# A change to a kernel

A Trainium2 kernel in Tile. Each change is traced through the code before it is run; then its result is given, and at the end why.

## The inputs

From the reference program:

~~~python
kernel_name = 'mk_conv_attn_hybrid_d2_conv_nhwc256_8cb289'
~~~

The reference program's inputs, by name, type and shape:

~~~text
x: float32 [8, 32, 32, 256]
L0_conv_conv_w: float32 [3, 3, 256, 192]
L0_conv_conv_b: float32 [192]
L0_conv_qkv_w: float32 [256, 192]
L0_conv_qkv_b: float32 [192]
L0_conv_attn_w: float32 [64, 64]
L0_conv_attn_b: float32 [64]
L0_conv_key_rel_w: float32 [63, 8]
L0_conv_key_rel_h: float32 [63, 8]
L1_attn_W_q: float32 [256, 128]
L1_attn_W_k: float32 [256, 128]
L1_attn_W_v: float32 [256, 128]
L1_attn_W_o: float32 [128, 256]
L1_attn_b_o: float32 [256]
L1_ffn_Wr: float32 [256, 8]
L1_ffn_br: float32 [8]
L1_ffn_W1: float32 [8, 256, 512]
L1_ffn_b1: float32 [8, 512]
L1_ffn_W2: float32 [8, 512, 256]
L1_ffn_b2: float32 [8, 256]
L1_ffn_gamma: float32 [256]
L1_ffn_beta: float32 [256]
~~~

## The kernel

This version passes the check below. Parts that the changes do not touch are left out, as marked.

~~~python
import math
from contextlib import ExitStack
from itertools import chain
import concourse.bass as bass
import concourse.tile as tile
from concourse import mybir
from concourse._compat import with_exitstack
from concourse.masks import make_identity
FP = mybir.dt.float32
I32 = mybir.dt.int32
AF = mybir.ActivationFunctionType
ALU = mybir.AluOpType
AX = mybir.AxisListType
PSUM = bass.MemoryType.PSUM
P = 128
B, HH, WW, C = 8, 32, 32, 256
S = HH * WW
NT = S // P
KC = C // P
NH, DH, DK = 8, 8, 64
HG = 4
NG = NH // HG
CO = C - DK
U = 128
E, F = 8, 512
NF = F // P
TOPK = 2
IB = 256
NIB = IB // P
GSIZE = 8
# ... lines 31 to 57 left out
):
# ... lines 59 to 61 left out
    const = ctx.enter_context(tc.tile_pool(name="const", bufs=1))
    keep = ctx.enter_context(tc.tile_pool(name="keep", bufs=1))
    mv2 = keep.tile([P, B, NT, 2], FP, tag="mv2", name="mv2")
    meanT = keep.tile([P, KC, B], FP, tag="meanT", name="meanT")
    dram = ctx.enter_context(tc.tile_pool(name="dram", bufs=1, space=bass.MemoryType.DRAM))
    Td = [dram.tile([P, NT, C], FP, tag=f"Td{b}", name=f"Td{b}") for b in range(B)]
    ident = const.tile([P, P], FP, tag="ident", name="ident")
    make_identity(nc, ident)
    ones = const.tile([P, P], FP, tag="ones", name="ones")
    nc.gpsimd.memset(ones, 1.0)
    def layer_stats(st, mv, n, eps):
        for i in range(n):
            nc.vector.bn_aggr(mv[:, i, :], st[:, i : i + 1, :])
        rs = mv[:, 0:n, 1:2]
        nc.vector.tensor_scalar(rs, rs, eps, None, ALU.add)
        nc.scalar.activation(rs, rs, AF.Sqrt)
        nc.vector.reciprocal(rs, rs)
    with ExitStack() as ph:
        wp = ph.enter_context(tc.tile_pool(name="wp", bufs=1))
        work = ph.enter_context(tc.tile_pool(name="work", bufs=1))
        drw = ph.enter_context(tc.tile_pool(name="drw", bufs=1, space=bass.MemoryType.DRAM))
        ps_lg = ph.enter_context(tc.tile_pool(name="ps_lg", bufs=2, space=PSUM))
        ps_st = ph.enter_context(tc.tile_pool(name="ps_st", bufs=3, space=PSUM))
        ps_po = ph.enter_context(tc.tile_pool(name="ps_po", bufs=1, space=PSUM))
        def load_image(b):
            t = work.tile([P, NT, C], FP, tag="T", name="T", bufs=2)
            eng = nc.gpsimd if b else nc.sync
            eng.dma_start(
                out=t.rearrange("p (r j) c -> p r j c", j=4), in_=xt[b].rearrange("(r p j) c -> p r j c", p=P, j=4)
            )
            return t
        T = {0: load_image(0)}
        def lg_tile(name):
            return ps_lg.tile([P, 2, 512], FP, tag="lg", name=name)
        def po_tile(name):
            return ps_po.tile([P, 512], FP, tag="po", name=name)
        def st_tile(name):
            return ps_st.tile([P, 512], FP, tag="st", name=name)
        raws = []
        for n, table in (("h", key_rel_h), ("w", key_rel_w)):
            raw = wp.tile([table.shape[0], DH], FP, tag=f"raw{n}", name=f"raw{n}")
            nc.scalar.dma_start(out=raw, in_=table)
            raws.append((n, raw))
        qkvw = wp.tile([P, KC, 3 * DK], FP, tag="qkvw", name="qkvw")
        nc.scalar.dma_start(out=qkvw, in_=qkv_w.rearrange("(k p) o -> p k o", p=P))
        kqb = wp.tile([P, 1], FP, tag="kqb", name="kqb")
        nc.sync.dma_start(out=kqb, in_=qkv_b[0 : 2 * DK].rearrange("(p o) -> p o", o=1))
        kqs = wp.tile([P, 1], FP, tag="kqs", name="kqs")
        nc.gpsimd.memset(kqs[0:DK, :], 1.0)
        nc.gpsimd.memset(kqs[DK : 2 * DK, :], DH**-0.5)
        kqbs = wp.tile([P, 1], FP, tag="kqbs", name="kqbs")
        nc.vector.tensor_tensor(kqbs, kqb, kqs, ALU.mult)
        vb = wp.tile([P, DK], FP, tag="vb", name="vb")
        nc.sync.dma_start(out=vb, in_=qkv_b[2 * DK :].partition_broadcast(P))
        l0b = wp.tile([P, 1, C], FP, tag="l0b", name="l0b")
        nc.sync.dma_start(out=l0b[:, 0, 0:CO], in_=conv_b.partition_broadcast(P))
        nc.sync.dma_start(out=l0b[:, 0, CO:C], in_=attn_b.partition_broadcast(P))
        taps = work.tile([P, 4096], FP, tag="F", name="taps", bufs=3)[:, 0 : 9 * KC * CO]
# ... lines 120 to 122 left out
        aw = wp.tile([DK, DK], FP, tag="aw", name="aw")
        nc.sync.dma_start(out=aw, in_=attn_w)
        wqkv1 = wp.tile([P, 3, KC, U], FP, tag="wqkv1", name="wqkv1")
        for i, w in enumerate((w_q, w_k, w_v)):
            nc.sync.dma_start(out=wqkv1[:, i], in_=w.rearrange("(k p) u -> p k u", p=P))
        wo = wp.tile([U, C], FP, tag="wo", name="wo")
        nc.sync.dma_start(out=wo, in_=w_o)
        bo = wp.tile([P, 1, C], FP, tag="bo", name="bo")
        nc.sync.dma_start(out=bo[:, 0, :], in_=b_o.partition_broadcast(P))
        gsel = wp.tile([P, P // GSIZE], FP, tag="gsel", name="gsel")
        nc.vector.tensor_reduce(gsel, ident.rearrange("p (g d) -> p g d", d=GSIZE), AX.X, ALU.add)
        gavg = wp.tile([P, P // GSIZE, GSIZE], FP, tag="gavg", name="gavg")
# ... lines 135 to 138 left out
        esel = wp.tile([P, 32], FP, tag="esel", name="esel")
        nc.vector.tensor_reduce(esel, ident.rearrange("p (c r) -> p r c", r=32), AX.X, ALU.add)
        hsel = wp.tile([P, HG], FP, tag="hsel", name="hsel")
        nc.vector.tensor_reduce(hsel, esel.rearrange("p (h d) -> p h d", d=DH), AX.X, ALU.add)
        mcols = []
        for i in range(2):
            mc = wp.tile([P, 4, 68], FP, tag=f"mcol{i}", name=f"mcol{i}")
            nc.gpsimd.memset(mc, 0.0)
            mcols.append(mc)
        tab = wp.tile([P, 1], FP, tag="tab", name="tab")
        vall = wp.tile([P, NT, (NH - 1) * (DH + 1) + 32], FP, tag="vall", name="vall")
        nc.gpsimd.memset(vall, 1.0)
        vown = vall[:, :, 0 : NH * (DH + 1)].rearrange("p t (h d) -> p t h d", d=DH + 1)
        NV, NQ = 6, WW // 4
        gdif = wp.tile([P, NV, KC, HH + 2, NQ], FP, tag="gdif", name="gdif")
        nc.gpsimd.memset(gdif, 0.0)
        gflat = gdif.rearrange("p v k h w -> p v k (h w)")
        def pt_tile(name):
            return work.tile([P, 2048], FP, tag="pt", name=name, bufs=4)
        def f_tile(name):
            return work.tile([P, 2, 4, 512], FP, tag="F", name=name, bufs=3)
        def tables():
            rel = []
            for n, raw in raws:
                M = raw.shape[0]
                rep = work.tile([P, 2048], FP, tag="pt", name=f"rep{n}", bufs=4)[0:M, 0:P].rearrange(
# ... lines 165 to 169 left out
                if n == "h":
                    bd = work.tile([P, 2048], FP, tag="pt", name="bdh", bufs=4)[:, 0 : M * HG]
                    bd = bd.rearrange("p (m h) -> p m h", h=HG)
                else:
                    bd = wp.tile([P, M, HG], FP, tag="bdw", name="bdw")
# ... lines 175 to 179 left out
            def half_w(rows, m, k):
                return bdw[rows, (m + 16 * k) * HG : (m + 16 * k + 16) * HG]
            NM = 48
            reld = wp.tile([P, NM, 16, HG], FP, tag="reld", name="reld")
            def reld_steps():
                nc.gpsimd.tensor_copy(reld4[:, :, 0, :], bdh[:, 0:NM, :])
                for j in range(1, 16):
                    eng = nc.vector if j % 2 else nc.gpsimd
                    eng.tensor_tensor(reld4[:, :, j, :], bdh[:, j : j + NM, :], bdh[:, 0:NM, :], ALU.subtract)
            reld4 = reld
            reld = reld.rearrange("p m j h -> p m (j h)")
            def half_h(rows, m, k):
                return reld[rows, m + 16 * k, :]
            return half_w, half_h, reld_steps
        def key_patterns():
            KM = []
            oh = wp.tile([P, 16 + DH], FP, tag="oh", name="oh")
            nc.vector.tensor_copy(oh[:, 0:1], esel[:, 0:1])
            nc.vector.tensor_tensor(oh[:, 1:16], esel[:, 1:16], esel[:, 0:1].to_broadcast([P, 15]), ALU.add)
            nc.vector.tensor_copy(oh[:, 16:24], esel[:, 24:32])
            for i in range(NG):
                km = wp.tile([P, 2, 4, P], FP, tag=f"km{i}", name=f"km{i}")
                for a in range(2):
                    kv = km[:, a].rearrange("p g (y x) -> p g y x", y=8)
                    for g in range(4):
                        nc.gpsimd.tensor_copy(kv[:, g], oh[:, 0:16].unsqueeze(1).to_broadcast([P, 8, 16]))
                        nc.gpsimd.tensor_tensor(
                            kv[:, g], kv[:, g], oh[:, 16:24].unsqueeze(2).to_broadcast([P, 8, 16]), ALU.add
                        )
                KM.append(km)
            return KM
        convw = wp.tile([P, NV, 3, KC * CO], FP, tag="convw", name="convw")
        def conv_weights(taps):
            taps = taps.rearrange("p (a b n) -> p b a n", a=3, b=3)
            w0, w1, w2 = (taps[:, i] for i in range(3))
            cw = [convw[:, v] for v in range(NV)]
            nc.scalar.mul(cw[4], w0, 0.25)
            nc.scalar.copy(cw[5], w2)
            nc.vector.tensor_tensor(cw[1], w0, w2, ALU.add)
            yield
            nc.vector.tensor_tensor(cw[0], cw[1], w1, ALU.add)
            nc.scalar.mul(cw[0], cw[0], -1.0 / 6)
            yield
            nc.vector.tensor_tensor(cw[1], cw[1], w1, ALU.subtract)
            nc.scalar.mul(cw[1], cw[1], -1.0 / 6)
            yield
            nc.vector.scalar_tensor_tensor(cw[3], w2, 4.0, w0, ALU.mult, ALU.add)
            yield
            nc.vector.scalar_tensor_tensor(cw[2], w1, 2.0, cw[3], ALU.mult, ALU.add)
            nc.scalar.mul(cw[2], cw[2], 1.0 / 24)
            yield
            nc.vector.scalar_tensor_tensor(cw[3], w1, -2.0, cw[3], ALU.mult, ALU.add)
            nc.scalar.mul(cw[3], cw[3], 1.0 / 24)
            yield
        def norm_steps(b, held):
            xT = pt_tile("xT").rearrange("p (k s) -> p k s", k=KC)
            st = work.tile([P, KC, 2, 6], FP, tag="gst", name="gst", bufs=2)
            mv = work.tile([P, KC, 2], FP, tag="gmv", name="gmv", bufs=2)
            for kc in range(KC):
                tp = lg_tile("tpx").rearrange("p q (j t) -> p (q j) t", j=4)
                for t in range(NT):
                    nc.tensor.transpose(tp[:, t, :], T[b][:, t, kc * P : (kc + 1) * P], ident)
                nc.vector.tensor_copy(xT[:, kc, :], tp.rearrange("p t k -> p (t k)"))
                for q in range(2):
                    nc.vector.bn_stats(st[:, kc, q, :], xT[:, kc, q * 512 : (q + 1) * 512])
                yield True
                nc.vector.bn_aggr(mv[:, kc, :], st[:, kc].rearrange("p q s -> p (q s)"))
            nc.gpsimd.tensor_tensor(T[b], T[b], l0b.to_broadcast([P, NT, C]), ALU.add)
            mean, var = mv[:, :, 0:1], mv[:, :, 1:2]
            pm = st_tile("pm")
            nc.tensor.matmul(pm[:, 0:KC], lhsT=gavg, rhs=mv[:, :, 0], start=True, stop=True)
            gm = work.tile([P, KC, 1], FP, tag="gm", name="gm", bufs=2)
            nc.vector.tensor_copy(gm[:, :, 0], pm[:, 0:KC])
            dm = work.tile([P, KC, 1], FP, tag="dm", name="dm", bufs=2)
            nc.vector.tensor_tensor(dm, mean, gm, ALU.subtract)
            nc.vector.tensor_tensor(dm, dm, dm, ALU.mult)
            nc.vector.tensor_tensor(dm, dm, var, ALU.add)
            yield True
            pv = st_tile("pv")
            nc.tensor.matmul(pv[:, 0:KC], lhsT=gavg, rhs=dm[:, :, 0], start=True, stop=True)
            gr = work.tile([P, KC], FP, tag="gr", name="gr", bufs=2)
            nc.vector.tensor_scalar(gr, pv[:, 0:KC], 1e-5, None, ALU.add)
            nc.scalar.activation(gr, gr, AF.Sqrt)
            nc.vector.reciprocal(gr, gr)
            xn = f_tile("x").rearrange("p a e s -> p (a e s)")[:, 0 : KC * S]
            xn = xn.rearrange("p (k a c j x) -> p k a c j x", k=KC, a=2, j=4, x=16)
            for kc in range(KC):
                for a in range(2):
                    nc.vector.tensor_scalar(
                        xn[:, kc, a],
                        xT[:, kc, a * 512 : (a + 1) * 512].rearrange("p (j x c) -> p c j x", j=4, x=16),
                        gm[:, kc, :],
                        gr[:, kc : kc + 1],
                        ALU.subtract,
                        ALU.mult,
                    )
            held["xn"] = xn
        def by_fours(xn):
            two = nc.vector.tensor_tensor
            def stt(out, one, factor, two):
                for a in range(2):
                    nc.vector.scalar_tensor_tensor(out[:, a], one[:, a], factor, two[:, a], ALU.mult, ALU.add)
            for part in range(2):
                for kc in range(KC):
                    d1, d2, d3, d4 = (xn[:, kc, :, :, j].rearrange("p a c x -> p a x c") for j in range(4))
                    v = [gdif[:, i, kc, 1 : HH + 1, :].rearrange("p (a x) c -> p a x c", a=2) for i in range(NV)]
                    if part == 0:
                        stt(v[2], d2, -4.0, d4)
                        yield
                        stt(v[3], d1, -4.0, d3)
                        yield
                        two(v[4], d4, d2, ALU.subtract)
                        two(v[5], d3, d1, ALU.subtract)
                        yield
                        two(v[0], v[2], v[3], ALU.add)
                        two(v[1], v[2], v[3], ALU.subtract)
                        yield
                        continue
                    stt(v[2], v[5], 2.0, v[4])
                    yield
                    stt(v[3], v[5], -2.0, v[4])
                    yield
                    stt(v[4], d2, -4.0, v[4])
                    yield
                    stt(v[4][:, :, :, 1:NQ], d4[:, :, :, 0 : NQ - 1], 4.0, v[4][:, :, :, 1:NQ])
                    yield
                    nc.vector.tensor_scalar(v[5], v[5], -4.0, None, ALU.mult)
                    two(v[5], v[5], d3, ALU.subtract)
                    two(v[5][:, :, :, 0 : NQ - 1], v[5][:, :, :, 0 : NQ - 1], d1[:, :, :, 1:NQ], ALU.add)
                    yield
        def input_steps(b, held):
            xn = held["xn"].rearrange("p k a c j x -> p k (a c j x)")
            kq = work.tile([P, S], FP, tag="kq", name="kq")
            pv = st_tile("pvv").rearrange("p (j c) -> p j c", c=DK)
            for q in range(2):
# ... lines 315 to 335 left out
                for j in range(4 * q, 4 * q + 4):
                    for kc in range(KC):
                        nc.tensor.matmul(
                            pv[:, j, :],
                            lhsT=xn[:, kc, j * P : (j + 1) * P],
                            rhs=qkvw[:, kc, 2 * DK : 3 * DK],
                            start=kc == 0,
                            stop=kc == KC - 1,
                        )
                    if j + 1 < NT:
                        yield 0.43, 0
            for g in range(NG):
                for a in range(2):
                    for hl in range(HG):
                        r = 32 * ((hl + 2 * a) % HG) + 16
                        h = g * HG + hl
                        nc.sync.dma_start(
                            out=KM[g][r : r + DH, a].rearrange("p e k -> p (e k)"),
                            in_=kq[h * DH : (h + 1) * DH, a * 512 : (a + 1) * 512],
                        )
            nc.vector.tensor_tensor(
                vown[:, :, :, 0:DH],
                pv.rearrange("p j (h d) -> p j h d", d=DH),
                vb.rearrange("p (h d) -> p h d", d=DH).unsqueeze(1).to_broadcast([P, NT, NH, DH]),
                ALU.add,
            )
            yield 0.43, 2
            kqv = kq.rearrange("p (x y) -> p x y", y=WW)
            rh = [work.tile([P, S], FP, tag="rh", name="rh", bufs=2) for _ in range(NG)]
            rw = f_tile("rw").rearrange("p a e s -> p (a e s)")
            rw = [rw[:, g * S : (g + 1) * S] for g in range(NG)]
            rwd = [drw.tile([P, S], FP, tag="rwd", name="rwd", bufs=2 * NG) for _ in range(NG)]
            rwq = work.tile([P, NT, NG, P], FP, tag="rwq", name="rwq")
            held.update(kq=kq, rh=rh, rwd=rwd, rwq=rwq)
            for which in range(2):
                for half in range(2):
                    prs = lg_tile("prel")
                    for i in range(16):
                        a = half * 16 + i
                        for g in range(NG):
                            rows = slice(DK + 32 * g, DK + 32 * g + 32)
                            dst = prs[:, g, i * 32 : (i + 1) * 32]
                            if which == 0:
                                table, mov, m = half_w, kqv[rows, :, a], WW - 1 - a
                            else:
                                table, mov, m = half_h, kqv[rows, a, :], HH - 1 - a
                            for k in range(2):
# ... lines 383 to 385 left out
                        if i == 7:
                            yield 1.4, 4 - which * half
                    for g in range(NG):
                        if which == 0:
                            dst = rw[g].rearrange("p (x y) -> p y x", y=WW)[:, half * 16 : half * 16 + 16, :]
                            src = prs[:, g, :].rearrange("p (y x) -> p y x", x=HH)
                        else:
                            dst, src = rh[g][:, half * 512 : (half + 1) * 512], prs[:, g, :]
                        if g == 0:
                            nc.vector.tensor_copy(dst, src)
                        else:
                            nc.scalar.copy(dst, src)
                    if which == 0 and half == 1:
                        for g in range(NG):
                            nc.sync.dma_start(out=rwd[g], in_=rw[g])
                    yield 1.4, 4 - which * half
            for t2 in range(NT // 2):
                tp = st_tile("tpw").rearrange("p (t g c) -> p t g c", t=2, g=NG)
# ... lines 404 to 407 left out
                if t2 % 2:
                    nc.vector.tensor_copy(rwq[:, t2 * 2 : t2 * 2 + 2], tp)
                else:
                    nc.scalar.copy(rwq[:, t2 * 2 : t2 * 2 + 2], tp)
                yield 0.43, 0
            held["units"] = [Unit(0, kq, rh, rwd)]
        def conv_steps(b, place):
            n = 3 * KC
            for r in range(2):
                four = T[b][:, 4 * r : 4 * r + 4, 0:CO]
                for pair in range(3):
                    pc = place[0]("pc")[:, 0 : 2 * CO].rearrange("p (v o) -> p v o", v=2)
                    for v in range(2):
                        for i in range(n):
                            dy, kc = divmod(i, KC)
                            at = (16 * r + dy) * NQ
                            nc.tensor.matmul(
                                pc[:, v, :],
                                lhsT=gflat[:, 2 * pair + v, kc, at : at + P],
                                rhs=convw[:, 2 * pair + v, dy, kc * CO : (kc + 1) * CO],
                                start=i == 0,
                                stop=i == n - 1,
                            )
                            if v and i == n - 1:
                                m = work.tile([P, 2, CO], FP, tag="m", name="m", bufs=2)
                                nc.scalar.copy(m, pc)
                                add = nc.gpsimd.tensor_tensor
                                if pair == 2:
                                    add(four[:, 0:4:3], four[:, 0:4:3], m, ALU.add)
                                else:
                                    sd = work.tile([P, 2, CO], FP, tag="sd", name="sd")
                                    add(sd[:, 0], m[:, 0], m[:, 1], ALU.add)
                                    add(sd[:, 1], m[:, 0], m[:, 1], ALU.subtract)
                                    if pair:
                                        nc.scalar.mul(sd[:, 1], sd[:, 1], 2.0)
                                    add(four[:, 0:2], four[:, 0:2], sd, ALU.add)
                                    if pair:
                                        nc.scalar.mul(m, sd, 4.0)
                                        sd = m
                                    add(four[:, 2:4], four[:, 2:4], sd, ALU.add)
                            yield
        class Unit:
            def __init__(self, n, kq, rh, rwd):
                self.g, self.half = divmod(n, 2)
                g, cols = self.g, slice(self.half * 512, self.half * 512 + 512)
                self.rh = rh[g][:, cols]
                self.F = f_tile("F")
                for a in range(2):
                    for hl in range(HG):
                        r = 32 * ((hl + 2 * a) % HG)
                        h = g * HG + hl
                        nc.sync.dma_start(
                            out=self.F[r : r + 16, a],
                            in_=rh[g][a * 64 + hl : a * 64 + 64 : HG, cols].unsqueeze(1).to_broadcast([16, 4, 512]),
                        )
                        nc.sync.dma_start(
                            out=self.F[r + 16 : r + 24, a],
                            in_=kq[DK + h * DH : DK + (h + 1) * DH, cols].unsqueeze(1).to_broadcast([DH, 4, 512]),
                        )
                for a in range(2):
                    for hl in range(HG):
                        r = 32 * ((hl + 2 * a) % HG)
                        nc.sync.dma_start(
                            out=self.F[r + 24 : r + 32, a],
                            in_=rwd[g].rearrange("(e j h) s -> h j e s", e=4, h=HG)[hl, :, :, cols],
                        )
                self.mx = work.tile([P, 4, HG], FP, tag="mx", name="mx", bufs=2)
                self.pts = {}
                self.po = None
            def score(self, n, rwq):
                i, hl = divmod(n, HG)
                if hl == 0:
                    self.my = work.tile([P, WW, HG], FP, tag="my", name="my", bufs=2)
                my = self.my
                lg = lg_tile("lg")
                for a in range(2):
                    r = 32 * ((hl + 2 * a) % HG)
                    nc.tensor.matmul(
                        lg[:, a, :],
# ... lines 487 to 491 left out
                nc.vector.tensor_reduce(
                    my[:, :, hl], lg.rearrange("p a (y x) -> p y a x", y=WW), AX.XY, ALU.max
                )
                if hl == HG - 1:
                    nc.vector.tensor_tensor(
                        my, my, rwq[:, self.half * 4 + i, self.g].rearrange("p (y h) -> p y h", h=HG), ALU.add
                    )
                    nc.vector.tensor_reduce(self.mx[:, i, :], my.rearrange("p y h -> p h y"), AX.X, ALU.max)
            def fold(self, n):
                mc = mcols[n % 2]
                for c in (0, 64):
                    nc.vector.tensor_scalar(mc[:, :, c : c + HG], self.mx, -1.0, None, ALU.mult)
                pm = st_tile("pmx")
                for i in range(4):
                    nc.tensor.transpose(pm[0:68, i * P : (i + 1) * P], mc[:, i, :], ident)
                mb = work.tile([P, 512], FP, tag="mb", name="mb")
                nc.vector.tensor_tensor(mb[0:68], pm[0:68], self.rh[0:68], ALU.add)
                F = self.F
                for a, r, c in ((0, slice(0, P, 32), slice(0, 4)), (1, slice(64, P, 32), slice(64, 66)), (1, slice(0, 64, 32), slice(66, 68))):
                    k = c.stop - c.start
                    nc.sync.dma_start(out=F[r, a], in_=mb[c].unsqueeze(1).to_broadcast([k, 4, 512]))
# ... lines 513 to 528 left out
            def gather(self, j, parts):
# ... lines 530 to 541 left out
                if parts[-1] == 3:
                    pt = self.pts.pop(j)
                    if j == NT - 1:
                        self.close()
                        if self.g == NG - 1 and self.half:
                            nc.scalar.activation(tab, pt[:, 3, 0:1], AF.Sqrt)
            def close(self):
                self.os = work.tile([P, 512], FP, tag="os", name="os")
                nc.scalar.copy(
                    self.os.rearrange("p (j t) -> p j t", j=4), self.po.rearrange("p (t j) -> p j t", j=4)
                )
            def settle(self, at):
# ... lines 554 to 557 left out
                rc = work.tile([P, 4, HG, 1], FP, tag="rc", name="rc", bufs=2)
                nc.vector.reciprocal(rc, pav[:, :, :, DH : DH + 1])
                nc.vector.tensor_tensor(
                    at[:, self.half * 4 : self.half * 4 + 4, self.g * 32 : self.g * 32 + 32].rearrange(
                        "p i (h d) -> p i h d", d=DH
                    ),
                    pav[:, :, :, 0:DH],
                    rc.to_broadcast([P, 4, HG, DH]),
                    ALU.mult,
                )
        NU = 2 * NG
        LAG = 2
        def conv_layer_attention(b, units, kq, rh, rwd, rwq, conv, early, ahead, more):
            at = work.tile([P, NT, DK], FP, tag="at", name="at")
            units.append(Unit(1, kq, rh, rwd))
            left = conv.left
            lead = NT + LAG
            first = min(left, 3 * KC)
            conv.run(first)
            left -= first
            for s in range(NU * NT + lead + 2):
                u, j = divmod(s, NT)
                w, k = divmod(s - lead, NT)
                g, l = divmod(s - lead - 1, NT)
                score, weigh, gather = u < NU, 0 <= w < NU, 0 <= g < NU
                if score:
                    units[u].score(2 * j, rwq)
                    if weigh:
                        units[w].weigh(k, (1,), st_tile)
                        units[w].weigh(k, (3,), st_tile)
                    if gather and l:
                        units[g].gather(l, (0, 1))
                    units[u].score(2 * j + 1, rwq)
                    if weigh:
                        units[w].weigh(k, (0,), st_tile)
                        units[w].weigh(k, (2,), st_tile)
                    if gather:
                        units[g].gather(l, (2, 3) if l else (0, 1, 2, 3))
                else:
                    if weigh:
                        units[w].weigh(k, (0,), st_tile)
                        units[w].weigh(k, (2,), st_tile)
                        units[w].weigh(k, (1, 3), lg_tile)
                    if gather:
                        units[g].gather(l, (0, 1, 2, 3))
                if g == NU:
                    more(KC, 0)
                if 0 <= g and g <= NU and l == 0 and g > 0:
                    units[g - 1].settle(at)
                if g == NU:
                    more(NT // 2, 0)
                if not weigh:
                    todo = -(-left // (lead - s))
                    conv.run(todo)
                    left -= todo
                if s == 5:
                    early()
                if s > NU * NT:
                    next(ahead, None)
                if s % NT == 0 and 0 < u <= NU:
                    units[u - 1].fold(u - 1)
                if s % NT == 0 and 0 < u < NU - 1:
                    units.append(Unit(u + 1, kq, rh, rwd))
            aT = pt_tile("aT")[0:DK, 0:S]
            for q in range(2):
                tp = st_tile("tpa").rearrange("p (j t) -> p j t", j=4)
                for j in range(4):
                    nc.tensor.transpose(tp[0:DK, j, :], at[:, q * 4 + j, :], ident)
                dst, src = aT[:, q * 512 : (q + 1) * 512], tp[0:DK].rearrange("p j t -> p (j t)")
                if q == 0:
                    nc.vector.tensor_copy(dst, src)
                else:
                    nc.scalar.copy(dst, src)
            more(KC, 0)
            pp = st_tile("pp").rearrange("p (t c) -> p t c", c=DK)
            for t in range(NT):
                nc.tensor.matmul(pp[:, t, :], lhsT=aT[:, t * P : (t + 1) * P], rhs=aw, start=True, stop=True)
            nc.vector.tensor_tensor(T[b][:, :, CO:C], pp, T[b][:, :, CO:C], ALU.add)
            more(0, 4)
        def attention_layer(b, fill, whole):
            st = work.tile([P, NT, 6], FP, tag="lst", name="lst")
            mv = work.tile([P, NT, 2], FP, tag="lmv", name="lmv")
# ... lines 640 to 645 left out
            for q in range(2):
                tps = [st_tile("tpn").rearrange("p (j t) -> p j t", j=4) for _ in range(KC)]
                for j in range(4):
                    t = q * 4 + j
                    n = work.tile([P, C], FP, tag="n", name="n", bufs=2)
# ... lines 651 to 695 left out
            rs = work.tile([P, NT, 1], FP, tag="rs", name="rs")
            rc = work.tile([P, NT, 1], FP, tag="rc1", name="rc1")
            pts = {}
            st2 = work.tile([P, NT, 6], FP, tag="lst", name="lst2")
            def scores(i):
# ... lines 701 to 710 left out
                nm = work.tile([P, 1], FP, tag="nm", name="nm", bufs=4)
# ... lines 712 to 727 left out
            def gather(ib):
                po = po_tile("po1")
                pt = pts.pop(ib)
                for jc in range(NT):
                    nc.tensor.matmul(
                        po[:, 0:IB], lhsT=v1[:, jc, :], rhs=pt[:, jc, :], start=jc == 0, stop=jc == NT - 1
                    )
                os = work.tile([P, 512], FP, tag="os", name="os1")[:, 0:IB]
                nc.scalar.copy(os, po[:, 0:IB])
                two = slice(ib * NIB, ib * NIB + NIB)
                nc.vector.reciprocal(rc[:, two], rs[:, two])
                return os
            def project(ib, os):
                pa = st_tile("pa1").rearrange("p (i c) -> p i c", c=C)
                for i in range(NIB):
                    nc.tensor.matmul(pa[:, i, :], lhsT=os[:, i * P : (i + 1) * P], rhs=wo, start=True, stop=True)
                for i in range(NIB):
                    t = ib * NIB + i
                    tt = T[b][:, t, :]
                    nc.vector.scalar_tensor_tensor(tt, pa[:, i, :], rc[:, t, :], tt, ALU.mult, ALU.add)
                    nc.vector.bn_stats(st2[:, t, :], tt)
                    nc.vector.bn_aggr(mv2[:, b, t, :], st2[:, t : t + 1, :])
# ... lines 750 to 772 left out
            mr = work.tile([P, NT], FP, tag="mr", name="mr")
            nc.vector.tensor_tensor(mr, m[:, :, 0], m[:, :, 1], ALU.mult)
            acc = work.tile([P, C], FP, tag="n", name="acc", bufs=2)
            if b + 1 < B:
                part = work.tile([P, C], FP, tag="n", name="part", bufs=2)
# ... lines 778 to 788 left out
        def token_mean(b, acc, mr):
            pmt = st_tile("pmt")
            for kc in range(KC):
                nc.tensor.matmul(
                    pmt[:, kc : kc + 1], lhsT=acc[:, kc * P : (kc + 1) * P], rhs=ones[:, 0:1], start=True, stop=True
                )
            nc.tensor.matmul(pmt[:, KC : KC + NT], lhsT=ones, rhs=mr, start=True, stop=True)
            mrs = work.tile([P, 1], FP, tag="mrs", name="mrs")
            nc.vector.tensor_reduce(mrs, pmt[:, KC : KC + NT], AX.X, ALU.add)
            nc.vector.tensor_scalar(meanT[:, :, b], pmt[:, 0:KC], mrs, 1.0 / S, ALU.subtract, ALU.mult)
        class Conv:
            def __init__(self, b):
                self.place = [po_tile]
                self.steps = conv_steps(b, self.place)
                self.left = 2 * NV * 3 * KC if b < B else 0
            def run(self, n):
                n = min(n, self.left)
                for _ in range(n):
                    next(self.steps)
                self.left -= n
            def whole(self):
                self.run(self.left % (6 * KC))
        with tc.manual_schedule(engines={mybir.EngineType.PE, mybir.EngineType.DVE}):
            held = {}
            half_w, half_h, reld_steps = tables()
            for _ in norm_steps(0, held):
                pass
            KM = key_patterns()
            steps = input_steps(0, held)
            for _ in range(4 + NT):
                next(steps)
            reld_steps()
            other = chain(by_fours(held["xn"]), conv_weights(taps))
            for _ in steps:
                for _ in range(3):
                    next(other, None)
            for _ in other:
                pass
        with tc.manual_schedule(engines={mybir.EngineType.PE}):
            conv = Conv(0)
            means = []
            for b in range(B):
# ... lines 831 to 833 left out
                def early():
                    if means:
                        token_mean(*means.pop())
                def ahead():
                    yield from norm_steps(b + 1, held)
                now, held = held, {}
                conv.place[0] = st_tile
                steps = iter(()) if last else input_steps(b + 1, held)
                following = Conv(b + 1)
                def more(n, products):
                    for _ in range(n):
                        next(steps, None)
                    if products and not last:
                        for _ in by_fours(held["xn"]):
                            pass
                    following.run(products)
# ... lines 850 to 858 left out
                def fill(us):
                    while us > 0:
                        took, products = next(steps, (None, None))
                        if took is None:
                            break
                        us -= took
                        conv.run(products)
# ... lines 866 to 869 left out
    small = ctx.enter_context(tc.tile_pool(name="small", bufs=1))
    fw = ctx.enter_context(tc.tile_pool(name="fw", bufs=2))
    work = ctx.enter_context(tc.tile_pool(name="fwork", bufs=2))
    ps_t = ctx.enter_context(tc.tile_pool(name="ps_t", bufs=2, space=PSUM))
    ps_h = ctx.enter_context(tc.tile_pool(name="ps_h", bufs=3, space=PSUM))
    ps_y = ctx.enter_context(tc.tile_pool(name="ps_y", bufs=3, space=PSUM))
    wr = small.tile([P, KC, E], FP, tag="wr", name="wr")
    nc.sync.dma_start(out=wr, in_=w_r.rearrange("(k p) e -> p k e", p=P))
    br = small.tile([B, E], FP, tag="br", name="br")
    nc.sync.dma_start(out=br, in_=b_r.partition_broadcast(B))
    b1sb = small.tile([E, F], FP, tag="b1sb", name="b1sb")
    nc.sync.dma_start(out=b1sb, in_=b1)
    b2sb = small.tile([E, C], FP, tag="b2sb", name="b2sb")
    nc.sync.dma_start(out=b2sb, in_=b2)
    gam = small.tile([P, C], FP, tag="gam", name="gam")
    nc.sync.dma_start(out=gam, in_=gamma.partition_broadcast(P))
    bet = small.tile([P, 1, C], FP, tag="bet", name="bet")
    nc.sync.dma_start(out=bet[:, 0, :], in_=beta.partition_broadcast(P))
    iota_i = small.tile([B, E], I32, tag="iota_i", name="iota_i")
    nc.gpsimd.iota(iota_i, pattern=[[1, E]], base=0, channel_multiplier=0)
    iota = small.tile([B, E], FP, tag="iota", name="iota")
    nc.vector.tensor_copy(iota, iota_i)
    def sm(shape, name):
        return small.tile(shape, FP, tag=name, name=name)
    plog = ps_t.tile([P, 512], FP, tag="t", name="plog")
    for kc in range(KC):
# ... lines 896 to 898 left out
    def softmax(dst, src, name):
        n = src.shape[1]
        m, d, s = sm([B, 1], f"{name}_m"), sm([B, n], f"{name}_d"), sm([B, 1], f"{name}_s")
        nc.vector.tensor_reduce(m, src, AX.X, ALU.max)
        nc.vector.tensor_scalar(d, src, m, None, ALU.subtract)
        nc.scalar.activation(dst, d, AF.Exp, accum_out=s)
        nc.vector.reciprocal(s, s)
        nc.vector.tensor_scalar(dst, dst, s, None, ALU.mult)
        return d
    rw = sm([B, E], "rw")
    softmax(rw, logits, "sm1")
    pload = ps_t.tile([P, 512], FP, tag="t", name="pload")
# ... lines 911 to 945 left out
    prow = ps_t.tile([P, 512], FP, tag="t", name="prow")
    pw = ps_t.tile([P, 512], FP, tag="t", name="pw")
# ... lines 948 to 956 left out
    idx_i = small.tile([1, TOPK * B], I32, tag="idx_i", name="idx_i")
# ... lines 958 to 963 left out
    ptr = ps_t.tile([P, 512], FP, tag="t", name="ptr")
# ... lines 965 to 970 left out
    pb = ps_t.tile([P, NF, TOPK * B], FP, tag="t", name="pb")
# ... lines 972 to 977 left out
    def load_image(b):
        t = work.tile([P, NT, C], FP, tag="T2", name="T2")
        nc.sync.dma_start(out=t, in_=Td[b])
        return t
    def load_experts(b):
        ws = []
        for k in range(TOPK):
            n = k * B + b
            e = nc.sync.value_load(idx_i[0:1, n : n + 1], min_val=0, max_val=E - 1)
            w1t = fw.tile([P, KC, F], FP, tag=f"w1_{k}", name=f"w1_{k}")
# ... lines 988 to 990 left out
            w2t = fw.tile([P, NF, C], FP, tag=f"w2_{k}", name=f"w2_{k}")
# ... lines 992 to 996 left out
    def scale_experts(b, ws):
        for k in range(TOPK):
            w2t = ws[k][1]
            nc.gpsimd.tensor_scalar(w2t, w2t, wbc[:, k * B + b : k * B + b + 1], None, ALU.mult)
# ... lines 1001 to 1004 left out
    for b in range(B):
# ... lines 1006 to 1009 left out
        n2 = work.tile([P, NT, C], FP, tag="n2", name="n2")
        n2T = work.tile([P, KC, S], FP, tag="n2T", name="n2T")
# ... lines 1012 to 1015 left out
        for kc in range(KC):
            for q in range(2):
                tp = ps_t.tile([P, 4, P], FP, tag="t", name="tp2")
# ... lines 1019 to 1026 left out
        pbr = ps_y.tile([P, C], FP, tag="y", name="pbr")
        nc.tensor.matmul(pbr, lhsT=dbc[:, b, :], rhs=b2sb, start=True, stop=True)
        bias = work.tile([P, 1, C], FP, tag="bias", name="bias")
# ... lines 1030 to 1036 left out
        for q in range(2):
            hT = work.tile([P, TOPK * NF, 512], FP, tag="hT", name="hT")
            for k in range(TOPK):
                for f in range(NF):
                    phd = ps_h.tile([P, 512], FP, tag="h", name="phd")
# ... lines 1042 to 1052 left out
            r = work.tile([P, 4, C], FP, tag="r", name="r")
            st = work.tile([P, 4, 6], FP, tag="fst", name="fst")
            mv = work.tile([P, 4, 2], FP, tag="fmv", name="fmv")
            for j in range(4):
                py = ps_y.tile([P, C], FP, tag="y", name="py")
# ... lines 1058 to 1069 left out
            y = work.tile([P, 4, C], FP, tag="yo", name="yo")
# ... lines 1071 to 1079 left out
_INS = [
# ... lines 1081 to 1103 left out
_OUTS = [((8, 32, 32, 256), "float32")]
def kernel(**inputs):
# ... lines 1106 to 1112 left out
    for name in _INS:
        a = _np.ascontiguousarray(inputs[name])
        arrays[f"in_{name}_dram"] = a
        args.append(nc.dram_tensor(f"in_{name}_dram", a.shape, _mybir.dt.from_np(a.dtype), kind="ExternalInput").ap())
    for i, (shape, dtype) in enumerate(_OUTS):
        dt = _mybir.dt.from_np(_np.dtype(dtype))
        args.append(nc.dram_tensor(f"out_{i}_dram", shape, dt, kind="ExternalOutput").ap())
# ... lines 1120 to 1124 left out
~~~

## The check

Each version is built for the chip and then run in the instruction-level simulator with its race detector on. The run must end, and the outputs must be finite and agree with the reference within bounds. A version can fail by a data race, a semaphore race, a deadlock, NaN or inf, wrong values, a read of memory that it has not written, or a refusal by the build. The simulator fills memory that was never written with NaN and refuses most reads of bytes that still belong to an earlier tile. Tile gives a tile its slot at its first write; tiles of one tag take their slots in the order in which the code first writes them, while other ready work may be reordered; a deadlock over slots is found when the kernel is built.

## Change 1, to the kernel above

~~~diff
--- before.py
+++ after.py
@@ -366,7 +366,7 @@
             rw = [rw[:, g * S : (g + 1) * S] for g in range(NG)]
             rwd = [drw.tile([P, S], FP, tag="rwd", name="rwd", bufs=2 * NG) for _ in range(NG)]
             rwq = work.tile([P, NT, NG, P], FP, tag="rwq", name="rwq")
-            held.update(kq=kq, rh=rh, rwd=rwd, rwq=rwq)
+            held.update(kq=kq, rh=rh, rwd=rwd, rwq=rwq, units=[Unit(0, kq)])
             for which in range(2):
                 for half in range(2):
                     prs = lg_tile("prel")
@@ -410,67 +410,70 @@
                 else:
                     nc.scalar.copy(rwq[:, t2 * 2 : t2 * 2 + 2], tp)
                 yield 0.43, 0
-            held["units"] = [Unit(0, kq, rh, rwd)]
+            held["units"][0].relate(rh, rwd)
         def conv_steps(b, place):
             n = 3 * KC
-            for r in range(2):
+            order = [(r, pair) for r in range(2) for pair in range(3)]
+            if b == 0:
+                order = [(r, pair) for pair in (2, 0, 1) for r in range(2)]
+            for r, pair in order:
                 four = T[b][:, 4 * r : 4 * r + 4, 0:CO]
-                for pair in range(3):
-                    pc = place[0]("pc")[:, 0 : 2 * CO].rearrange("p (v o) -> p v o", v=2)
-                    for v in range(2):
-                        for i in range(n):
-                            dy, kc = divmod(i, KC)
-                            at = (16 * r + dy) * NQ
-                            nc.tensor.matmul(
-                                pc[:, v, :],
-                                lhsT=gflat[:, 2 * pair + v, kc, at : at + P],
-                                rhs=convw[:, 2 * pair + v, dy, kc * CO : (kc + 1) * CO],
-                                start=i == 0,
-                                stop=i == n - 1,
-                            )
-                            if v and i == n - 1:
-                                m = work.tile([P, 2, CO], FP, tag="m", name="m", bufs=2)
-                                nc.scalar.copy(m, pc)
-                                add = nc.gpsimd.tensor_tensor
-                                if pair == 2:
-                                    add(four[:, 0:4:3], four[:, 0:4:3], m, ALU.add)
-                                else:
-                                    sd = work.tile([P, 2, CO], FP, tag="sd", name="sd")
-                                    add(sd[:, 0], m[:, 0], m[:, 1], ALU.add)
-                                    add(sd[:, 1], m[:, 0], m[:, 1], ALU.subtract)
-                                    if pair:
-                                        nc.scalar.mul(sd[:, 1], sd[:, 1], 2.0)
-                                    add(four[:, 0:2], four[:, 0:2], sd, ALU.add)
-                                    if pair:
-                                        nc.scalar.mul(m, sd, 4.0)
-                                        sd = m
-                                    add(four[:, 2:4], four[:, 2:4], sd, ALU.add)
-                            yield
+                pc = place[0]("pc")[:, 0 : 2 * CO].rearrange("p (v o) -> p v o", v=2)
+                for v in range(2):
+                    for i in range(n):
+                        dy, kc = divmod(i, KC)
+                        at = (16 * r + dy) * NQ
+                        nc.tensor.matmul(
+                            pc[:, v, :],
+                            lhsT=gflat[:, 2 * pair + v, kc, at : at + P],
+                            rhs=convw[:, 2 * pair + v, dy, kc * CO : (kc + 1) * CO],
+                            start=i == 0,
+                            stop=i == n - 1,
+                        )
+                        if v and i == n - 1:
+                            m = work.tile([P, 2, CO], FP, tag="m", name="m", bufs=2)
+                            nc.scalar.copy(m, pc)
+                            add = nc.gpsimd.tensor_tensor
+                            if pair == 2:
+                                add(four[:, 0:4:3], four[:, 0:4:3], m, ALU.add)
+                            else:
+                                sd = work.tile([P, 2, CO], FP, tag="sd", name="sd")
+                                add(sd[:, 0], m[:, 0], m[:, 1], ALU.add)
+                                add(sd[:, 1], m[:, 0], m[:, 1], ALU.subtract)
+                                if pair:
+                                    nc.scalar.mul(sd[:, 1], sd[:, 1], 2.0)
+                                add(four[:, 0:2], four[:, 0:2], sd, ALU.add)
+                                if pair:
+                                    nc.scalar.mul(m, sd, 4.0)
+                                    sd = m
+                                add(four[:, 2:4], four[:, 2:4], sd, ALU.add)
+                        yield
         class Unit:
-            def __init__(self, n, kq, rh, rwd):
+            def __init__(self, n, kq):
                 self.g, self.half = divmod(n, 2)
-                g, cols = self.g, slice(self.half * 512, self.half * 512 + 512)
+                self.cols = slice(self.half * 512, self.half * 512 + 512)
+                self.F = f_tile("F")
+                for a, hl, r in self.places():
+                    h = self.g * HG + hl
+                    nc.sync.dma_start(
+                        out=self.F[r + 16 : r + 24, a],
+                        in_=kq[DK + h * DH : DK + (h + 1) * DH, self.cols].unsqueeze(1).to_broadcast([DH, 4, 512]),
+                    )
+            def places(self):
+                return [(a, hl, 32 * ((hl + 2 * a) % HG)) for a in range(2) for hl in range(HG)]
+            def relate(self, rh, rwd):
+                g, cols = self.g, self.cols
                 self.rh = rh[g][:, cols]
-                self.F = f_tile("F")
-                for a in range(2):
-                    for hl in range(HG):
-                        r = 32 * ((hl + 2 * a) % HG)
-                        h = g * HG + hl
-                        nc.sync.dma_start(
-                            out=self.F[r : r + 16, a],
-                            in_=rh[g][a * 64 + hl : a * 64 + 64 : HG, cols].unsqueeze(1).to_broadcast([16, 4, 512]),
-                        )
-                        nc.sync.dma_start(
-                            out=self.F[r + 16 : r + 24, a],
-                            in_=kq[DK + h * DH : DK + (h + 1) * DH, cols].unsqueeze(1).to_broadcast([DH, 4, 512]),
-                        )
-                for a in range(2):
-                    for hl in range(HG):
-                        r = 32 * ((hl + 2 * a) % HG)
-                        nc.sync.dma_start(
-                            out=self.F[r + 24 : r + 32, a],
-                            in_=rwd[g].rearrange("(e j h) s -> h j e s", e=4, h=HG)[hl, :, :, cols],
-                        )
+                for a, hl, r in self.places():
+                    nc.sync.dma_start(
+                        out=self.F[r : r + 16, a],
+                        in_=rh[g][a * 64 + hl : a * 64 + 64 : HG, cols].unsqueeze(1).to_broadcast([16, 4, 512]),
+                    )
+                for a, hl, r in self.places():
+                    nc.sync.dma_start(
+                        out=self.F[r + 24 : r + 32, a],
+                        in_=rwd[g].rearrange("(e j h) s -> h j e s", e=4, h=HG)[hl, :, :, cols],
+                    )
                 self.mx = work.tile([P, 4, HG], FP, tag="mx", name="mx", bufs=2)
                 self.pts = {}
                 self.po = None
@@ -569,10 +572,11 @@
         LAG = 2
         def conv_layer_attention(b, units, kq, rh, rwd, rwq, conv, early, ahead, more):
             at = work.tile([P, NT, DK], FP, tag="at", name="at")
-            units.append(Unit(1, kq, rh, rwd))
+            units.append(Unit(1, kq))
+            units[1].relate(rh, rwd)
             left = conv.left
             lead = NT + LAG
-            first = min(left, 3 * KC)
+            first = max(0, left - 3 * lead)
             conv.run(first)
             left -= first
             for s in range(NU * NT + lead + 2):
@@ -617,7 +621,8 @@
                 if s % NT == 0 and 0 < u <= NU:
                     units[u - 1].fold(u - 1)
                 if s % NT == 0 and 0 < u < NU - 1:
-                    units.append(Unit(u + 1, kq, rh, rwd))
+                    units.append(Unit(u + 1, kq))
+                    units[u + 1].relate(rh, rwd)
             aT = pt_tile("aT")[0:DK, 0:S]
             for q in range(2):
                 tp = st_tile("tpa").rearrange("p (j t) -> p j t", j=4)
@@ -814,13 +819,11 @@
             for _ in norm_steps(0, held):
                 pass
             KM = key_patterns()
+            reld_steps()
             steps = input_steps(0, held)
-            for _ in range(4 + NT):
-                next(steps)
-            reld_steps()
             other = chain(by_fours(held["xn"]), conv_weights(taps))
-            for _ in steps:
-                for _ in range(3):
+            for n, _ in enumerate(steps):
+                for _ in range(1 if n < 4 + NT else 2):
                     next(other, None)
             for _ in other:
                 pass
~~~

### Trace

1. The hunks, in order.
- H1: `Unit(0, kq)` is built before the `which` loop. Its tag "F" tile (bufs=3) is now first written before `rw`, which also has tag "F".
- H2a: the end of `input_steps` calls `relate(rh, rwd)` on unit 0.
- H2b: `conv_steps` loops over a list `order`; for b == 0 the pair order is 2, 0, 1. It touches PSUM `pc`, `m`, `sd`, `T[b]`, `gflat`, `convw`.
- H2c: `Unit` splits into `__init__` (kq rows of `F`) and `relate` (rh and rwd rows, `mx`).
- H3: unit 1 is built and related; `first = max(0, left - 3 * lead)`.
- H4: later units are built and related in place.
- H5: the prologue calls `reld_steps()` before `input_steps`, and `other` (`by_fours`, then `conv_weights(taps)`) advances 1 step for n < 12 and 2 steps afterwards, inside a manual schedule on PE and DVE.

2. Do H2c, H3 and H4 write the same bytes of `F`? For a = 0, r = 0, 32, 64, 96; for a = 1, r = 64, 96, 0, 32. Rows r..r+16 come from `rh`, r+16..r+24 from `kq`, r+24..r+32 from `rwd`, as before. `self.rh`, `mx`, `pts` and `po` are set in `relate`, which runs for units 0 to 3 before `score`. `kq` is produced in the q loop (partly left out) above the line that builds unit 0. Contents match.

3. Does H2b change the result? Each pair only adds into `four`, and `pc` opens with `start=i == 0`. The yield count stays 6 × 2 × 6 = 72 = `2 * NV * 3 * KC`. Only the fp32 summation order moves.

4. H3 by numbers: lead = 10. For b = 0, left = 72, first = 42, remainder 30. Steps s = 0..9 run ceil(30/10) = 3 each, ending at 0. Steps with s ≥ 42 compute ceil(0/negative) = 0. All 72 products are issued.

5. H5, `reld_steps` earlier: it reads `bdh`, written in `tables()`, which precedes it. `reld` is written before its readers in the which = 1 half. Closed by program order.

6. Tag "F" in the passing prologue. First writes in order: `taps` (load in left-out lines 120 to 122), `xn`, `rw`, unit 0's `F`. The first three fill 3 slots. The fourth needs a release; its first writes are DMAs on the sync queue, which is not in the manual schedule, and no PE or DVE instruction needs it until `score`. `by_fours` and `conv_weights` finish meanwhile and free slots.

7. Tag "F" after H1. Order: `taps`, `xn`, unit 0's `F`, `rw`. Now `rw` is the fourth. Its first write for g = 0 is `nc.vector.tensor_copy(dst, src)` at which = 0, half = 0, on DVE, whose order is fixed by `tc.manual_schedule(engines={PE, DVE})`. Question: is one of the three holders released without any DVE instruction issued after that copy?

8. Position of that copy. The removed line `range(4 + NT)` gives 12 steps as the count up to the end of the projections. The printed part has 7 yields in the j loop plus `yield 0.43, 2`, which is 8; the other 4 fall in left-out lines 315 to 335 if the count ends there. So n = 0..11 are those steps, n = 12 is the yield at `i == 7`, and the copy into `rw[0]` is issued while producing n = 13. Steps of `other` issued before it: 12 × 1 + 2 = 14.

9. Length of `other`. `by_fours` part 0 has 4 yields per kc, 8 in all; part 1 has 5 per kc, 10 in all; total 18. After 14 steps, part 0 is done, part 1 kc = 0 is done (13), and kc = 1 has issued only `stt(v[2], v[5], 2.0, v[4])`. Still to come on DVE and reading `xn`: `stt(v[4], d2, -4.0, v[4])` (step 16), the `d4` term (17), the `d3` and `d1` terms (18). If the hidden yield count differs, with x ≥ 12 yields before n = x the total is 12 + 2(x + 1 − 12); reaching 18 needs x = 14, six hidden yields, against the four the constant indicates. With x < 12 the total is smaller still.

10. The three holders at that point.
- `xn`: its release depends on all accessors, including steps 16 to 18, which stand behind the blocked copy in DVE order.
- `taps`: read by `conv_weights`, steps 19 onward, with `nc.vector.tensor_tensor(cw[1], w0, w2, ALU.add)` and others on DVE, also behind it.
- unit 0's `F`: `relate` writes rows from `rwd[g]`, filled by `nc.sync.dma_start(out=rwd[g], in_=rw[g])`, so it depends on `rw` itself.
No slot can be freed. `tc.manual_schedule(engines={PE, DVE})` keeps the DVE instructions in code order, so the later readers cannot pass the waiting copy. The cycle is: copy into `rw` needs a slot, the slot needs `xn` or `taps` released, the release needs DVE instructions ordered after the copy.

11. Could `rw` take the third slot instead? Tiles of one tag are first written in code order, and the kq DMAs in `Unit.__init__` come before any write to `rw`. The g = 1 copy, `nc.scalar.copy(dst, src)`, writes the same tile and needs the same missing slot. That route is shut.

12. Remaining place: steady state, b + 1's `input_steps` via `more` and `fill`. There the order is `xn`, unit 0's `F`, `rw`, beside the last unit's `F` of image b, and `by_fours` is issued by `more(0, 4)`. Only PE is manually ordered there. The driver lines are partly left out, so this is not settled, and it lies after the prologue anyway.

13. Remaining place: `conv.run(42)` ahead of the score loop uses `conv.place[0]`; each `pc` is evacuated by `nc.scalar.copy(m, pc)` once its twelfth product is issued, and the open fourth `pc` (42 = 3 × 12 + 6) closes at s = 1. It holds one PSUM slot while `score` uses tag "lg", a different pool, so no cycle forms. No pool grows and no new operand kind appears.

14. Weighing. The data contents close in steps 2 to 5. The slot cycle of steps 7 to 11 lies in the prologue for image 0, does not depend on timing, and rests on the printed `bufs=3`, the write order and the yield counts; its one soft point is the hidden yield count, which would have to be two higher than indicated. The forecast is a deadlock over the tag "F" slots, found when the kernel is built.

Verdict before the run: it deadlocks (chance of passing: 10 in 100).

### Result

The version deadlocked.

~~~text
DeadlockException: Deadlock detected!
Tile T_2800 (needed by I-2801, InstDMACopy from kernel.py::89) is waiting for a slot of tag 'T' (without tag= or offset=, a tile's tag is its name) of pool 'work' (bufs=2); all of that tag's slots are held by T_695, T_97.
Tile prel_510 (needed by I-511, InstMatmult from kernel.py::383) is waiting for a slot of tag 'lg' of pool 'ps_lg' (bufs=2); all of that tag's slots are held by prel_355, prel_431.
Tile rw_342 (needed by I-425, InstTensorCopy from kernel.py::395) is waiting for a slot of tag 'F' of pool 'work' (bufs=3); all of that tag's slots are held by F_346, taps_117, x_212.
If the tiles on a line above must be live at the same time, raise bufs= for their tag or give some of them another tag.
  line 1123, in kernel: with _tile.TileContext(nc) as tc:
~~~

## Trying a fix

Steps 7 to 11 found it: `rw_342`, first written by `I-425`, lacks a tag "F" slot held by `F_346`, `taps_117` and `x_212`. The uncopied `prel_355` and `prel_431` block `prel_510`; `T_2800` waits behind image 0. For `xn` to give up its slot, eighteen steps of `by_fours` must precede that copy; fourteen do.

~~~diff
--- before.py
+++ after.py
@@ -823,6 +823,6 @@
             steps = input_steps(0, held)
             other = chain(by_fours(held["xn"]), conv_weights(taps))
-            for n, _ in enumerate(steps):
-                for _ in range(1 if n < 4 + NT else 2):
+            for _ in steps:
+                for _ in range(2):
                     next(other, None)
             for _ in other:
~~~

Two steps over the first nine yields issue all 18 steps of `by_fours` before the copy into `rw`, so `xn` can give up its slot without waiting for that copy. The six steps of `conv_weights` follow within twelve yields and free `taps` too; they need only its load. The early `F` of unit 0 stays. The risk lies in later images, where left-out lines of `attention_layer` may use tag "F" while that unit and `rw` are live. Chance of passing: 77 in 100.

The patched version passed the check.

The run confirms that `rw` gets a slot at two steps per yield; it was not run on a chip. "fourteen do" and the reason given for `T_2800` rest on left-out lines. The patch cures the fault, and gives up the slower pace of `other` during the projections. The later-image risk did not show in this run.

## Why change 1 failed

In Tile a slot frees only after all accessors of its tile finish, and a manual schedule keeps the DVE instructions in code order. A DVE write that needs a slot therefore needs some holder whose DVE accessors all come before it. In the passing kernel `rw` took the third slot, and the fourth tile, the `F` of unit 0, was built only after the `which` loop. At three steps per yield all of `by_fours` and `conv_weights` stood before it in code order, and its first write was a sync DMA outside the manual schedule, so its wait held up neither. The build refuses the new order.

On a chip. The build stops while the instructions are being ordered, so no program exists and nothing reaches a chip.

The trace in hindsight. The forecast was right. Step 10 decided it, on steps 7 and 9. Step 8's count of 14 rested on left-out lines; the result confirms that `xn` and `taps` were both unreleased at the copy, not the exact count. Step 12 rested on left-out driver lines; the patched version keeps `Unit(0, kq)` early, `first = max(0, left - 3 * lead)` and the pair order of step 3, so the doubts of steps 12 and 13 close when it is built, and in the run the reordered sums stay within bounds. No run tested one of these hunks alone.

To carry over. When a change moves a tile's first write earlier within a shared tag, list the first writes against `bufs`, and for the tile that must wait check, where its first write is on a manually ordered engine, that some holder's last access on that engine is issued before it, and that no other access of that holder depends on the tile that waits or is manually ordered behind an instruction that does.
